# A change to a kernel

A Trainium2 kernel in raw Bass. Each change is traced through the code before it is run; then its result is given, and at the end why.

## The inputs

From the reference program:

~~~python
kernel_name = 'mk_metaformer_d1_conv_nhwc512_7bcb44'
~~~

The reference program's inputs, by name, type and shape:

~~~text
x: float32 [64, 14, 14, 512]
L0_conv_Wu: float32 [512, 1024]
L0_conv_bu: float32 [1024]
L0_conv_Wv: float32 [512, 1024]
L0_conv_bv: float32 [1024]
L0_conv_Wo: float32 [1024, 512]
L0_conv_bo: float32 [512]
L0_conv_rpe_pos_w: float32 [2, 512]
L0_conv_rpe_pos_b: float32 [512]
L0_conv_rpe_w1: float32 [512, 512]
L0_conv_rpe_b1: float32 [512]
L0_conv_rpe_w2: float32 [512, 512]
L0_conv_rpe_b2: float32 [512]
L0_conv_rpe_w3: float32 [512, 512]
L0_conv_rpe_b3: float32 [512]
L0_conv_rpe_out_w: float32 [512, 1024]
L0_conv_rpe_out_b: float32 [1024]
L0_ffn_fc1_w: float32 [2048, 512]
L0_ffn_fc1_b: float32 [2048]
L0_ffn_fc2_w: float32 [256, 2048]
L0_ffn_fc2_b: float32 [256]
~~~

## The kernel

This version passes the check below. Parts that the changes do not touch are left out, as marked.

~~~python
from contextlib import ExitStack
import numpy as np
import concourse.bass as bass
from concourse import mybir
F32 = mybir.dt.float32
F32R = mybir.dt.float32r
U32 = mybir.dt.uint32
ALU = mybir.AluOpType
ACT = mybir.ActivationFunctionType
P = 128
IMAGES, SIDE = 64, 14
POS = SIDE * SIDE
HALF = POS // 2
ROWS_HALF = SIDE // 2
TOKENS = IMAGES * POS
TILES = TOKENS // P
E = 512
EC = E // P
D = 1024
DC = D // P
HID = 2048
HC = HID // P
LL = E // 2
LC = LL // P
REL = 2 * SIDE - 1
NREL = REL * REL
W_REL = -(-NREL // 4) * 4
OT = -(-NREL // P)
CC = 16
CHUNKS = D // CC
VC = P
V_PIECES = 4
FIRST_PIECES = (0, 20, 40, 58, IMAGES)
MORE_PIECES = tuple(range(0, IMAGES + 1, IMAGES // V_PIECES))
TROWS = ROWS_HALF + SIDE
GT = 4
GROUPS = -(-TILES // GT)
# ... lines 38 to 40 left out
def rel_mlp(nc, d, env):
    L = 4
    HW = W_REL // 2
    PIECE = 2048
    W1_BANKS = LC * HID // 512
    with ExitStack() as ctx:
        sb = lambda n, s, t=F32: ctx.enter_context(nc.sbuf_tensor(n, s, t))
        sem = lambda n: ctx.enter_context(nc.semaphore(n))
# ... lines 49 to 55 left out
        H = [[sb(f"mlp_h{p}{i}", [P, EC, OT * P], F32R) for p in ("hi", "lo")] for i in range(2)]
        relu_sq = sb("mlp_relu_sq", [P, 2, 2, W_REL])
        relu, sq = relu_sq[:, 0], relu_sq[:, 1]
        T = sb("mlp_T", [P, OT * P])
        R = sb("mlp_R", [1, W_REL])
# ... lines 61 to 64 left out
        banks = [ctx.enter_context(nc.psum_tensor(f"mlp_ps{i}", [P, 512], F32)) for i in range(8)]
# ... lines 66 to 83 left out
        SPLIT_AT = {(0, 1): 0, (1, 1): 1, (2, 0): 2, (2, 1): 3, (2, 3): 4}
# ... lines 85 to 122 left out
        def _(pe):
            def three(out, a, b, first, last):
                for i, (p, q) in enumerate(((0, 0), (0, 1), (1, 0))):
                    mm = nc.tensor.matmul(out, a[p], b[q], start=(first and i == 0), stop=(last and i == 2))
                return mm
            pe.wait_ge(pos_loaded, 48)
            for l in range(L):
                if l:
                    pe.wait_ge(w_lo, l)
                for m in range(EC):
# ... lines 133 to 138 left out
                    for n in range(2):
# ... lines 140 to 142 left out
                        for k in range(EC):
                            if m == 0 and n == 0:
                                pe.wait_ge(lo_ready, EC * (l - 1) + k + 1)
                            three(out[n], [t[:, k, c] for t in w[(l - 1) % 2]], [half(t[:, k, 0:W_REL], n) for t in H[(l - 1) % 2]],
                                  k == 0, False)
                        if m == 0 and n == 0:
                            if l == 1:
                                pe.wait_ge(ones_set, 1)
# ... lines 151 to 163 left out
            for t in range(OT):
                for n in range(2):
# ... lines 166 to 170 left out
                    for k in range(EC):
                        if t == 0 and n == 0:
                            pe.wait_ge(lo_ready, EC * (L - 1) + k + 1)
                        mm = three(banks[2 * (t % 3) + n][:], [p[:, k, t * P:(t + 1) * P] for p in H[(L - 1) % 2]],
# ... lines 175 to 185 left out
            for k in range(EC):
                pe.wait_ge(fc1_loaded[k % 2], 16 * (k // 2 + 1))
                for r in range(LC):
                    if fed[k, r]:
                        for n in range(HID // 512):
                            mm = nc.tensor.matmul(banks[HID // 512 * r + n][:], interp[:, k, r * P:(r + 1) * P], fc1[k % 2][:, n * 512:(n + 1) * 512],
                                                  start=not fed[:k, r].any(), stop=(k == last_fed[r]))
                            if k == last_fed[r]:
                                mm.then_inc(w1_prod, 1)
# ... lines 195 to 197 left out
        def _(act):
            for l in range(L):
                if l:
                    for n in range(2):
                        act.wait_ge(summed, 2 * (l - 1) + n + 1)
                        if l > 1 and n == 0:
                            act.wait_ge(prod, 2 * EC * l)
                        nc.scalar.activation(half(R, n), banks[6 + n][0:1, 0:HW], ACT.Sqrt, scale=1.0 / E).then_inc(rooted, 1)
# ... lines 206 to 240 left out
        def _(pool):
            for n, i in enumerate(SPLIT_AT.values()):
                pool.wait_ge(w_hi, n + 1)
                nc.gpsimd.tensor_tensor(pieces[i][2], stage[i], pieces[i][1].bitcast(F32), ALU.subtract).then_inc(w_lo, 1)
        @block.vector
        def _(dve):
# ... lines 247 to 251 left out
            for l in range(L):
                for m in range(EC):
# ... lines 254 to 257 left out
                    dve.wait_ge(squared, use + 1)
                    if m == 0 and l:
                        dve.wait_ge(summed, 2 * l)
                    elif m:
# ... lines 262 to 282 left out
def values(nc, d, env):
    with ExitStack() as ctx:
        sb = lambda n, s, t=F32: ctx.enter_context(nc.sbuf_tensor(n, s, t))
        sem = lambda n: ctx.enter_context(nc.semaphore(n))
# ... lines 287 to 299 left out
        psT = [ctx.enter_context(nc.psum_tensor(f"psTA{i}", [P, E], F32)) for i in range(2)]
        psV = [[ctx.enter_context(nc.psum_tensor(f"psVA{i}{n}", [P, 512], F32)) for n in range(2)] for i in range(2)]
        b_loaded, const_set = sem("bv_loaded"), sem("constA")
        WU_AFTER = 4
        WU_PARTS = EC
# ... lines 305 to 311 left out
        PAIRS = TILES // 2
        def tiles_of(piece):
            return -(-FIRST_PIECES[piece + 1] * POS // P)
        def before_pair(piece):
            return min((tiles_of(piece) + 6) // 2, PAIRS)
        def first_pair(step):
            for s in range(2):
                step(0, s, True)
        def more_pairs(eng, step, lo, hi):
            with eng.Fori(lo, hi) as j:
                for s in range(2):
                    step(j, s, False)
        @block.sync
        def _(sp):
            def load(j, s, first):
                sp.wait_ge(normed, 2 * j + s - 1)
                sp.dma_start(x[s][:], d["x"][bass.ds((2 * j + s) * P, P), :]).then_inc(x_loaded[s], 16)
            def first_v(piece):
                stored = tiles_of(piece)
                for s in range(2):
                    sp.wait_ge(v_stored[s], 16 * ((stored + 1 - s) // 2))
                load_v(sp, nc, env, 0, 0, piece, FIRST_PIECES)
            b = d["L0_conv_bv"]
            sp.dma_start(bvb[:], bass.AP(b.tensor, 0, [[0, P], [1, D]])).then_inc(b_loaded, 16)
            def first_wu(half):
                if half:
                    sp.wait_ge(wu_lo, WU_PARTS // 2)
                src = d["L0_conv_Wu"].rearrange("(k p) n -> p k n", p=P)[:, half * EC // 2:(half + 1) * EC // 2, :]
                sp.dma_start(wu_stage, src).then_inc(wu_staged, 16)
            def first_x():
                sp.wait_ge(wu_lo, WU_PARTS)
                sp.dma_start(in_pairs(env.x, GT), token_pairs(d["x"], 0, GT)).then_inc(env.x_loaded, 16)
# ... lines 344 to 362 left out
        def _(pool):
            nc.gpsimd.memset(minus_half[:], -0.5).then_inc(const_set, 1)
            pool.wait_ge(const_set, 1)
            def root(j, s, first):
                pool.wait_ge(var_ready, 2 * j + s + 1)
                if not first:
                    pool.wait_ge(normed, 2 * j + s - 1)
                nc.gpsimd.tensor_tensor(rstd[s][:], var[s][:], minus_half[:], ALU.pow).then_inc(rstd_ready, 1)
# ... lines 371 to 387 left out
        def _(dve):
            def norm(j, s, first):
                t = 2 * j + s
                dve.wait_ge(x_loaded[s], 16 * (j + 1) if not first else 16)
                nc.vector.bn_stats(stat[s][:], x[s][:]).then_inc(chain, 1)
                dve.wait_ge(chain, t + 1)
# ... lines 394 to 397 left out
                dve.wait_ge(rstd_ready, t + 1)
                if not first:
                    dve.wait_ge(turned, t - 1)
                nc.vector.tensor_scalar(xn[s][:], x[s][:], mv[s][:, 0:1], rstd[s][:], ALU.subtract, ALU.mult).then_inc(normed, 1)
            def low(j, s, first):
                t = 2 * j + s
                dve.wait_ge(hi_ready, t + 1)
                if not first:
                    dve.wait_ge(v_prod, t - 1)
                nc.vector.tensor_tensor(xtl[s][:], psT[s][:], xth[s][:].bitcast(F32), ALU.subtract).then_inc(lo_ready, 1)
            def bias(j, s, first):
                t = 2 * j + s
                dve.wait_ge(v_prod, t + 1)
                if not first:
                    dve.wait_ge(v_stored[s], 16 * j)
                for n in range(2):
                    c = slice(n * 512, (n + 1) * 512)
                    nc.vector.tensor_tensor(v[s][:, c], psV[s][n][:], bvb[:, c], ALU.add).then_inc(v_pre, 1)
# ... lines 416 to 434 left out
        def _(pe):
            def turn(j, s, first):
                t = 2 * j + s
                pe.wait_ge(normed, t + 1)
                if not first:
                    pe.wait_ge(lo_ready, t - 1)
                for k in range(EC):
                    mm = nc.tensor.transpose(psT[s][:, k * P:(k + 1) * P], xn[s][:, k * P:(k + 1) * P], ident[:])
                mm.then_inc(turned, 1)
            def project(j, s, first):
                t = 2 * j + s
                pe.wait_ge(lo_ready, t + 1)
                if not first:
                    pe.wait_ge(v_pre, 2 * (t - 1))
                parts = [(xth[s], wvh), (xth[s], wvl), (xtl[s], wvh)]
                for n in range(2):
                    for k in range(EC):
                        for i, (a, b) in enumerate(parts):
                            mm = nc.tensor.matmul(psV[s][n][:], a[:, k * P:(k + 1) * P], b[:, k, n * 512:(n + 1) * 512],
                                                  start=(k == 0 and i == 0), stop=(k == EC - 1 and i == 2))
                mm.then_inc(v_prod, 1)
            turn(0, 0, True)
            turn(0, 1, True)
            project(0, 0, True)
            turn(1, 0, False)
            project(0, 1, True)
            turn(1, 1, False)
            with pe.Fori(1, PAIRS - 1) as j:
                for s in range(2):
                    project(j, s, False)
                    turn(j + 1, s, False)
            for s in range(2):
                project(PAIRS - 1, s, False)
        @block.scalar
        def _(act):
            def high(j, s, first):
                t = 2 * j + s
                act.wait_ge(turned, t + 1)
                if not first:
                    act.wait_ge(v_prod, t - 1)
                nc.scalar.copy(xth[s][:], psT[s][:]).then_inc(hi_ready, 1)
            def silu(j, s, first):
                t = 2 * j + s
                act.wait_ge(v_pre, 2 * (t + 1))
                nc.scalar.activation(v[s][:], v[s][:], ACT.Silu).then_inc(v_act, 1)
                act.wait_ge(v_act, t + 1)
                act.dma_start(env.v_dram[bass.ds(t * P, P), :], v[s][:]).then_inc(v_stored[s], 16)
            high(0, 0, True)
            high(0, 1, True)
            with act.Fori(1, PAIRS) as j:
                for s in range(2):
                    high(j, s, False)
                    silu(j - 1, s, False)
            for s in range(2):
                silu(PAIRS - 1, s, False)
            for s in range(2):
                act.wait_ge(v_stored[s], 16 * PAIRS)
def load_v(sp, nc, env, j, s, piece, bounds=MORE_PIECES):
    b0, b1 = bounds[piece:piece + 2]
    for kh in range(2):
        src = env.v_dram.rearrange("(b q) c -> q b c", q=POS)[
            kh * HALF:(kh + 1) * HALF, b0:b1, bass.ds((2 * j + s) * VC, VC)]
        sp.dma_start(env.v[s][:, kh, b0:b1, :], src).then_inc(env.v_loaded[s], 16)
def load_T(sp, nc, env, n, par):
    for p in range(ROWS_HALF):
        src = env.a_rows[bass.ds(n, 1), p]
        sp.dma_start(env.T[par][p * SIDE:(p + 1) * SIDE].rearrange("q (r s) c -> q r (s c)", r=TROWS),
                     src.rearrange("o q r f -> (o q) r f")).then_inc(env.T_loaded[par], 16)
def token_pairs(rows, g, nt):
    return rows[bass.ds(g * GT * P, nt * P), :].rearrange("(t p e) c -> p t (e c)", p=P, e=2)
def in_pairs(t, nt):
    return t[:, 0:nt, :].rearrange("p (t e) c -> p t (e c)", e=2)
def convolve(nc, d, env):
    VCH = D // VC
    TPV = VC // CC
    HQ = CC // 2
    BANKS = HQ // 2
    with ExitStack() as ctx:
        sb = lambda n, s, t=F32: ctx.enter_context(nc.sbuf_tensor(n, s, t))
        sem = lambda n: ctx.enter_context(nc.semaphore(n))
        env.v.append(sb("vB1", [HALF, 2, IMAGES, VC]))
        v, T, v_loaded, T_loaded = env.v, env.T, env.v_loaded, env.T_loaded
        y = [sb(f"yB{i}", [P, HQ, POS]) for i in range(2)]
        ps = [ctx.enter_context(nc.psum_tensor(f"psB{i}", [P, 512], F32)) for i in range(2 * BANKS)]
        y_stored = [sem(f"yB_stored{i}") for i in range(2)]
        bank_ready, out_dve, out_act = sem("bank_ready"), sem("y_out_dve"), sem("y_out_act")
        block = ctx.enter_context(nc.Block())
        @block.sync
        def _(sp):
            def store_y(n, par):
                for h in range(2):
                    dst = env.y_dram.rearrange("(n h q) (b p) -> n h b q p", h=2, q=HQ, p=POS)[bass.ds(n, 1), h]
                    sp.dma_start(dst.rearrange("o b q p -> (o b) q p"), y[par][h * IMAGES:(h + 1) * IMAGES]).then_inc(y_stored[par], 16)
            def chunk(j, s, tt, first, last):
                n = 2 * TPV * j + TPV * s + tt
                if not (first and n < 2):
                    sp.wait_ge(bank_ready, BANKS * (n - 1))
                    load_T(sp, nc, env, n, tt % 2)
                if 2 <= tt < 2 + V_PIECES:
                    if s == 0:
                        load_v(sp, nc, env, j, 1, tt - 2)
                    elif not last:
                        load_v(sp, nc, env, j + 1, 0, tt - 2)
                if not (first and n < 2):
                    sp.wait_ge(out_dve, BANKS // 2 * (n - 1))
                    sp.wait_ge(out_act, BANKS // 2 * (n - 1))
                    store_y(n - 2, tt % 2)
            for s in range(2):
                for tt in range(TPV):
                    chunk(0, s, tt, True, False)
            with sp.Fori(1, VCH // 2 - 1) as j:
                for s in range(2):
                    for tt in range(TPV):
                        chunk(j, s, tt, False, False)
            for s in range(2):
                for tt in range(TPV):
                    chunk(VCH // 2 - 1, s, tt, False, True)
            for n in (CHUNKS - 2, CHUNKS - 1):
                sp.wait_ge(out_dve, BANKS // 2 * (n + 1))
                sp.wait_ge(out_act, BANKS // 2 * (n + 1))
                store_y(n, n % 2)
            for s in range(2):
                sp.wait_ge(y_stored[s], 16 * CHUNKS)
        @block.tensor
        def _(pe):
            def chunk(j, s, tt, first):
                n = 2 * TPV * j + TPV * s + tt
                par = tt % 2
                if tt == 0:
                    pe.wait_ge(v_loaded[s], 2 * V_PIECES * 16 * (j + 1))
                pe.wait_ge(T_loaded[par], ROWS_HALF * 16 * (TPV * j + TPV // 2 * s + tt // 2 + 1))
                for h in range(2):
                    for qq in range(BANKS):
                        bank = ps[par * BANKS + qq]
                        if h == 0 and not (first and n < 2):
                            pe.wait_ge(out_dve if qq % 2 == 0 else out_act, BANKS // 2 * (n - 2) + qq // 2 + 1)
                        for q in (2 * qq, 2 * qq + 1):
                            for kh in range(2):
                                c = h * HQ + q
                                mm = nc.tensor.matmul(bank[h * IMAGES:(h + 1) * IMAGES, (q % 2) * POS:(q % 2 + 1) * POS],
                                                      v[s][:, kh, :, tt * CC + c],
                                                      T[par][:, kh * HALF:kh * HALF + POS, c],
                                                      start=(kh == 0), stop=(kh == 1))
                        if h == 1:
                            mm.then_inc(bank_ready, 1)
            for s in range(2):
                for tt in range(TPV):
                    chunk(0, s, tt, True)
            with pe.Fori(1, VCH // 2) as j:
                for s in range(2):
                    for tt in range(TPV):
                        chunk(j, s, tt, False)
        def evacuate(eng, copy, done, odd):
            def chunk(j, s, tt, first):
                n = 2 * TPV * j + TPV * s + tt
                par = tt % 2
                if not (first and n < 2):
                    eng.wait_ge(y_stored[par], 32 * (TPV * j + TPV // 2 * s + tt // 2))
                for qq in range(odd, BANKS, 2):
                    eng.wait_ge(bank_ready, BANKS * n + qq + 1)
                    copy(y[par][:, 2 * qq:2 * qq + 2, ::-1],
                         ps[par * BANKS + qq][:, 0:2 * POS].rearrange("p (q n) -> p q n", q=2)).then_inc(done, 1)
            for s in range(2):
                for tt in range(TPV):
                    chunk(0, s, tt, True)
            with eng.Fori(1, VCH // 2) as j:
# ... lines 601 to 604 left out
        def _(dve):
            evacuate(dve, nc.vector.tensor_copy, out_dve, 0)
        @block.scalar
        def _(act):
            evacuate(act, nc.scalar.copy, out_act, 1)
def groups(nc, d, env):
    G = GT * P
    GP = G // 2
    YR, HR = 4, 3
    with ExitStack() as ctx:
        sb = lambda n, s, t=F32: ctx.enter_context(nc.sbuf_tensor(n, s, t))
        psum = lambda n: ctx.enter_context(nc.psum_tensor(n, [P, 512], F32))
        sem = lambda n: ctx.enter_context(nc.semaphore(n))
# ... lines 618 to 642 left out
        stats2, means2, var2_ready, rstd2_ready = sem("stats2"), sem("means2"), sem("var2_ready"), sem("rstd2_ready")
        xn_ready, turned, xth_ready, xtl_ready, bo_added = (sem(n) for n in ("xn_ready", "turned", "xth_ready", "xtl_ready", "bo_added"))
        u_prod, u_ready, z_made, zh_ready, zl_ready, wo_used, acc_ready = (
            sem(n) for n in ("u_prod", "u_ready", "z_made", "zh_ready", "zl_ready", "wo_used", "acc_ready"))
        x1_ready, xn2_ready, s_ready, r_ready = (sem(n) for n in ("x1_ready", "xn2_ready", "s_ready", "r_ready"))
        ll_prod, llh_ready, lll_ready = sem("ll_prod"), sem("llh_ready"), sem("lll_ready")
        h_prod, h_act, hl_ready, h_used = sem("h_prod"), sem("h_act"), sem("hl_ready"), sem("h_used")
        s4_ready, rest_ready, lln_ready, out_ready = sem("s4_ready"), sem("rest_ready"), sem("lln_ready"), sem("out_ready")
        warmed, col_set = sem("warmed"), sem("col_set")
        staged = [sem(f"w_staged{i}") for i in range(2)]
        w_hi, w_lo = sem("w_hi"), sem("w_lo")
        block = ctx.enter_context(nc.Block())
        x_rows = d["x"]
        out_rows = d["out"]
        CONSTS = 4
        pieces = []
        for src, (hi, lo) in ((d["L0_conv_Wo"], env.wo), (env.w1_dram, env.w1), (d["fc2_wT"], env.w2)):
            src = src.rearrange("(k p) n -> p k n", p=P)
            for i in range(2):
                k = slice(i * src.shape[1] // 2, (i + 1) * src.shape[1] // 2)
                pieces.append((src[:, k, :], hi[:, k, :], lo[:, k, :]))
        WO = 2
        def stage(i):
            k = pieces[i][0].shape[1]
            return (x1, r)[i % 2].rearrange("p i c -> p (i c)").rearrange("p (k n) -> p k n", k=k)
        def tiles(g):
            return max(0, min(GT, TILES - GT * g)) if g >= 0 else 0
        def iterations(eng, step):
            for g in range(3):
                step(g, tiles(g), tiles(g - 1), tiles(g - 2), tiles(g + 1), g)
            with eng.Fori(3, GROUPS - 2) as g:
                step(g, GT, GT, GT, GT, 3)
            for g in range(GROUPS - 2, GROUPS + 2):
                step(g, tiles(g), tiles(g - 1), tiles(g - 2), tiles(g + 1), 3)
        @block.sync
        def _(sp):
            def load_constants():
                for t, name in ((bu, "bu"), (b1, "b1")):
                    sp.dma_start(t[:], d[name]).then_inc(const_loaded, 16)
                for t, name, n in ((bo, "L0_conv_bo", E), (b2, "L0_ffn_fc2_b", LL)):
                    sp.dma_start(t[:], bass.AP(d[name].tensor, 0, [[0, P], [1, n]])).then_inc(const_loaded, 16)
            def load_x(g, nt):
                sp.dma_start(in_pairs(x, nt), token_pairs(x_rows, g, nt)).then_inc(x_loaded, 16)
            def load_y(g, m, nt):
                sp.dma_start(y[:, m % YR, 0:nt * P], env.y_dram[m * P:(m + 1) * P, bass.ds(g * G, nt * P)]).then_inc(y_loaded[m % YR], 16)
            for i, (src, _, _) in enumerate(pieces):
                if i == WO:
                    load_constants()
                    for m in range(YR):
                        load_y(0, m, GT)
                if i >= 2:
                    sp.wait_ge(w_lo, i - 1)
                sp.dma_start(stage(i), src).then_inc(staged[i % 2], 16)
            def step(g, cur, prev, last, nxt, age):
                if last:
                    sp.wait_ge(out_ready, GT // 2 * (g - 2) + last // 2)
                    sp.dma_start(token_pairs(out_rows, g - 2, last), in_pairs(r, last)).then_inc(out_stored, 16)
                if cur:
                    for m in range(YR, DC):
                        sp.wait_ge(z_made, DC * g + m - YR + 1)
                        load_y(g, m, cur)
                if nxt:
                    for m in range(YR):
                        sp.wait_ge(z_made, DC * g + m + YR + 1)
                        load_y(g + 1, m, nxt)
                    sp.wait_ge(bo_added, GT * g + cur)
                    load_x(g + 1, nxt)
            iterations(sp, step)
            sp.wait_ge(out_stored, 16 * GROUPS)
        @block.gpsimd
        def _(pool):
            nc.gpsimd.memset(minus_half[:], -0.5).then_inc(half_set, 1)
            pool.wait_ge(half_set, 1)
            def first_norm(g, nt):
                pool.wait_ge(var1_ready, g + 1)
                nc.gpsimd.tensor_tensor(rstd1[:, 0:nt], var1[:, 0:nt], minus_half[:, 0:nt], ALU.pow).then_inc(rstd1_ready, 1)
            first_norm(0, GT)
            pool.wait_ge(const_loaded, 16 * CONSTS)
            def step(g, cur, prev, last, nxt, age):
                if prev:
                    pool.wait_ge(var2_ready, g)
                    nc.gpsimd.tensor_tensor(rstd2[:, 0:prev], var2[:, 0:prev], minus_half[:, 0:prev], ALU.pow).then_inc(rstd2_ready, 1)
                for i in range(GT):
                    if i % 2 and i < prev:
                        pool.wait_ge(s_ready, GT * (g - 1) + i + 1)
                        if age >= 2:
                            pool.wait_ge(rest_ready, g - 1)
                        nc.gpsimd.tensor_tensor(s4[:, i // 2, :], s[:, i - 1, :], s[:, i, :], ALU.add).then_inc(s4_ready, 1)
                    if i < cur:
                        if i == 0:
                            pool.wait_ge(xn_ready, GT * g + cur)
                            if age == 0:
                                pool.wait_ge(w_lo, len(pieces) - 1)
                        if prev:
                            pool.wait_ge(r_ready, GT * (g - 1) + i + 1)
                        nc.gpsimd.tensor_tensor(x1[:, i, :], x[:, i, :], bo[:], ALU.add).then_inc(bo_added, 1)
                if nxt:
                    first_norm(g + 1, nxt)
            iterations(pool, step)
        @block.tensor
        def _(pe):
            def turn(g, i, age):
                pe.wait_ge(xn_ready, GT * g + i + 1)
                if age:
                    pe.wait_ge(x1_ready, GT * (g - 1) + i + 1)
                for k in range(EC):
                    mm = nc.tensor.transpose(acc[i][:, k * P:(k + 1) * P], xn[:, i, k * P:(k + 1) * P], ident[:])
                mm.then_inc(turned, 1)
            def three(out, a, b, first, last):
                for i, (p, q) in enumerate(((0, 0), (0, 1), (1, 0))):
                    mm = nc.tensor.matmul(out, a[p], b[q], start=(first and i == 0), stop=(last and i == 2))
                return mm
            def step(g, cur, prev, last, nxt, age):
                n, pairs = cur * P, prev * P // 2
                def make_u(m):
                    if m == 0:
                        pe.wait_ge(xtl_ready, GT * g + cur)
                    if m >= 2:
                        pe.wait_ge(u_ready, DC * g + m - 1)
                    elif age >= 2:
                        pe.wait_ge(h_act, 2 * HC * (g - 1))
                    for k in range(EC):
                        c = slice(m * P, (m + 1) * P)
                        mm = three(work[m % 2][:, 0:n], [w[:, k, c] for w in env.wu], [t[:, k, 0:n] for t in (xth, xtl)],
                                   k == 0, k == EC - 1)
                    mm.then_inc(u_prod, 1)
                def make_ll():
                    pe.wait_ge(s4_ready, GT // 2 * (g - 1) + prev // 2)
                    if age >= 2:
                        pe.wait_ge(lln_ready, g - 1)
                    for t in range(prev // 2):
                        for c in range(LC):
                            mm = nc.tensor.transpose(ffn[1][:, c * GP + t * P:c * GP + (t + 1) * P],
                                                     s4[:, t, c * P:(c + 1) * P], ident[:])
                    mm.then_inc(ll_prod, 1)
                def use_z(q):
                    if age == 0 and q == 0:
                        pe.wait_ge(w_lo, WO)
                    pe.wait_ge(zl_ready, DC * g + q + 1)
                    for i in range(cur):
                        t = slice(i * P, (i + 1) * P)
                        mm = three(acc[i][:], [z[:, q % 2, t] for z in (zh, zl)], [w[:, q, :] for w in env.wo], q == 0, q == DC - 1)
                        if q == DC - 1:
                            mm.then_inc(acc_ready, 1)
                        elif i == cur - 1:
                            mm.then_inc(wo_used, 1)
                def make_h(m):
                    if age == 1 and m == 0:
                        pe.wait_ge(w_lo, len(pieces))
                    if m == 0:
                        pe.wait_ge(lll_ready, g)
                    if m >= 2:
                        pe.wait_ge(h_act, 2 * (HC * (g - 1) + m - 1))
                    elif cur:
                        pe.wait_ge(u_ready, DC * g + DC - 1 + m)
                    else:
# ... lines 799 to 804 left out
                def use_h(q):
                    pe.wait_ge(hl_ready, HC * (g - 1) + q + 1)
                    for t in range(prev // 2):
                        c = slice(t * P, (t + 1) * P)
                        mm = three(ffn[t][:, 0:LL], [h[:, q % HR, c] for h in (hh, hl)], [w[:, q, :] for w in env.w2],
                                   q == 0, q == HC - 1)
                    mm.then_inc(h_used, 1)
                for m in range(DC):
                    if cur:
                        make_u(m)
                    if prev and m == DC - 1:
                        make_ll()
                    if cur and m >= 1:
                        use_z(m - 1)
                if prev:
                    make_h(0)
                    make_h(1)
                if cur:
                    use_z(DC - 1)
                for m in range(2, HC):
                    if m >= HC - GT and m - (HC - GT) < nxt:
                        turn(g + 1, m - (HC - GT), True)
                    if prev:
# ... lines 828 to 836 left out
        def _(act):
            def high(g, i):
                act.wait_ge(turned, GT * g + i + 1)
                nc.scalar.copy(xth[:, :, i * P:(i + 1) * P], acc[i][:].rearrange("p (k t) -> p k t", k=EC)).then_inc(xth_ready, 1)
            def split_high(i):
                act.wait_ge(staged[i % 2], 16 * (i // 2 + 1))
                nc.scalar.copy(pieces[i][1], stage(i)).then_inc(w_hi, 1)
# ... lines 844 to 849 left out
            def high_ll(g, pairs):
                act.wait_ge(ll_prod, g)
                nc.scalar.copy(llh[:, :, 0:pairs], ffn[1][:].rearrange("p (c t) -> p c t", c=LC)[:, :, 0:pairs]).then_inc(llh_ready, 1)
            def step(g, cur, prev, last, nxt, age):
                n, pairs = cur * P, prev * P // 2
                if cur:
                    for m in range(DC):
                        act.wait_ge(u_prod, DC * g + m + 1)
                        if age or m >= 2:
                            act.wait_ge(zl_ready, DC * g + m - 1)
                        nc.scalar.activation(u[:, m % 2, 0:n], work[m % 2][:, 0:n], ACT.Silu, bias=bu[:, m:m + 1]).then_inc(u_ready, 1)
                        if age == 0 and WO + m < len(pieces):
                            split_high(WO + m)
                if prev:
                    high_ll(g, pairs)
                    nc.scalar.activation(warm[:, 1:2], half_col[:], ACT.Gelu).then_inc(warmed, 1)
                for m in range(HC):
                    if m >= HC - GT and m - (HC - GT) < nxt:
                        high(g + 1, m - (HC - GT))
                    if prev:
                        act.wait_ge(h_prod, HC * (g - 1) + m + 1)
                        if age >= 2 or m >= 2:
                            act.wait_ge(hl_ready, HC * (g - 1) + m - 1)
                        if age >= 2 or m >= HR:
                            act.wait_ge(h_used, HC * (g - 1) + m - HR + 1)
                        for dst in (hf[:, m % 2, 0:pairs], hh[:, m % HR, 0:pairs]):
                            nc.scalar.activation(dst, work[m % 2][:, 0:pairs], ACT.Gelu, bias=b1[:, m:m + 1]).then_inc(h_act, 1)
                if nxt:
                    nc.scalar.activation(warm[:, 0:1], half_col[:], ACT.Silu).then_inc(warmed, 1)
            iterations(act, step)
        @block.vector
        def _(dve):
            def statistics(g, lo, hi, src, stat, done):
                for i in range(lo, hi):
                    nc.vector.bn_stats(stat[:, i, :], src[:, i, :]).then_inc(done, 1)
            def variances(g, nt, stat, stats, mv, means, var, eps, done):
                dve.wait_ge(stats, GT * g + nt)
                nc.vector.memset(step_in[:], 0.0)
                for i in range(nt):
                    nc.vector.bn_aggr(mv[:, i, :], stat[:, i, :]).then_inc(means, 1)
                dve.wait_ge(means, GT * g + nt)
                nc.vector.tensor_scalar(var[:, 0:nt], mv[:, 0:nt, 1], eps, None, ALU.add).then_inc(done, 1)
            def norm(i):
                nc.vector.tensor_scalar(xn[:, i, :], x[:, i, :], mv1[:, i, 0:1], rstd1[:, i:i + 1],
                                        ALU.subtract, ALU.mult).then_inc(xn_ready, 1)
            def low(g, i):
                dve.wait_ge(xth_ready, GT * g + i + 1)
                t = slice(i * P, (i + 1) * P)
                nc.vector.tensor_tensor(xtl[:, :, t], acc[i][:].rearrange("p (k t) -> p k t", k=EC),
                                        xth[:, :, t].bitcast(F32), ALU.subtract).then_inc(xtl_ready, 1)
            def second_norm(g, i, age):
                if age >= 2 and i == 0:
                    dve.wait_ge(s4_ready, GT // 2 * g)
                if i == 0:
                    dve.wait_ge(rstd2_ready, g + 1)
                    if age >= 2:
                        dve.wait_ge(out_stored, 16 * g)
                nc.vector.tensor_scalar(r[:, i, :], x1[:, i, :], mv2[:, i, 0:1], rstd2[:, i:i + 1],
                                        ALU.subtract, ALU.mult).then_inc(xn2_ready, 1)
                dve.wait_ge(xn2_ready, GT * g + i + 1)
                even_odd = r[:, i, :].rearrange("p (c e) -> p c e", e=2)
                nc.vector.tensor_tensor(s[:, i, :], even_odd[:, :, 0], even_odd[:, :, 1], ALU.add).then_inc(s_ready, 1)
                dve.wait_ge(s_ready, GT * g + i + 1)
                nc.vector.tensor_tensor(r[:, i, :], r[:, i, :], x1[:, i, :], ALU.add).then_inc(r_ready, 1)
            dve.wait_ge(x_loaded, 16)
            statistics(0, 0, GT, x, stat1, stats1)
            variances(0, GT, stat1, stats1, mv1, means1, var1, LN1_EPS, var1_ready)
            dve.wait_ge(rstd1_ready, 1)
            for i in range(GT):
                norm(i)
            def split_low(i):
                dve.wait_ge(w_hi, i + 1)
                nc.vector.tensor_tensor(pieces[i][2], stage(i), pieces[i][1].bitcast(F32), ALU.subtract).then_inc(w_lo, 1)
            for i in range(GT):
                low(0, i)
            for i in range(WO):
                split_low(i)
            nc.vector.memset(half_col[:], 0.5).then_inc(col_set, 1)
            dve.wait_ge(const_loaded, 16 * CONSTS)
            nc.vector.tensor_scalar(b2[:], b2[:], 0.5, None, ALU.mult).then_inc(b2_halved, 1)
            dve.wait_ge(b2_halved, 1)
            def next_norm(g, nt, stage):
                if stage in (0, 1):
                    if stage == 0:
                        dve.wait_ge(x_loaded, 16 * (g + 1))
                    statistics(g, 2 * stage, min(2 * stage + 2, nt), x, stat1, stats1)
                elif stage == 2:
                    variances(g, nt, stat1, stats1, mv1, means1, var1, LN1_EPS, var1_ready)
                else:
                    if stage == 3:
                        dve.wait_ge(rstd1_ready, g + 1)
                        dve.wait_ge(turned, GT * g)
                    for i in range(2 * (stage - 3), min(2 * (stage - 3) + 2, nt)):
                        norm(i)
            def first_sum(g, i):
                dve.wait_ge(acc_ready, GT * g + i + 1)
                dve.wait_ge(bo_added, GT * g + i + 1)
                nc.vector.tensor_tensor(x1[:, i, :], acc[i][:], x1[:, i, :], ALU.add).then_inc(x1_ready, 1)
            NORM_AT = (4, 5, 6, 8, 9)
            def add_sum(g, t):
                blocks = r[:, 2 * t:2 * t + 2, :].rearrange("p e (c w) -> p e c w", w=2)
                add = lln[:, t, :].unsqueeze(1).unsqueeze(3).broadcast_to([P, 2, LL, 2])
                nc.vector.tensor_tensor(blocks, blocks, add, ALU.add).then_inc(out_ready, 1)
            def step(g, cur, prev, last, nxt, age):
                n, pairs = cur * P, prev * P // 2
                for m in range(DC):
                    if m < last // 2:
                        if m == 0:
                            dve.wait_ge(lln_ready, g - 1)
                            dve.wait_ge(r_ready, GT * (g - 2) + last)
                        add_sum(g - 2, m)
                    if cur:
                        dve.wait_ge(u_ready, DC * g + m + 1)
                        dve.wait_ge(y_loaded[m % YR], 16 * (DC // YR * g + m // YR + 1))
                        z = u[:, m % 2, 0:n]
                        nc.vector.tensor_tensor(z.rearrange("c (t e p) -> c t e p", e=2, p=P), z.rearrange("c (t e p) -> c t e p", e=2, p=P),
                                                y[:, m % YR, 0:n].rearrange("c (t p e) -> c t e p", e=2, p=P), ALU.mult).then_inc(z_made, 1)
                        dve.wait_ge(z_made, DC * g + m + 1)
                        if m >= 2:
                            dve.wait_ge(wo_used, (DC - 1) * g + m - 1)
                        elif age:
                            dve.wait_ge(acc_ready, GT * g)
                        nc.vector.tensor_copy(zh[:, m % 2, 0:n], z).then_inc(zh_ready, 1)
                        dve.wait_ge(zh_ready, DC * g + m + 1)
                        nc.vector.tensor_tensor(zl[:, m % 2, 0:n], z, zh[:, m % 2, 0:n].bitcast(F32), ALU.subtract).then_inc(zl_ready, 1)
                        if age == 0 and WO + m < len(pieces):
                            split_low(WO + m)
                    if prev:
                        if 0 < m < 3:
                            dve.wait_ge(x1_ready, GT * (g - 1) + prev)
                            statistics(g - 1, 2 * m - 2, min(2 * m, prev), x1, stat2, stats2)
                            if m == 2:
                                variances(g - 1, prev, stat2, stats2, mv2, means2, var2, LN2_EPS, var2_ready)
                        elif 3 <= m < 3 + prev:
                            second_norm(g - 1, m - 3, age)
                        if m == DC - 1:
                            dve.wait_ge(llh_ready, g)
                            nc.vector.tensor_tensor(lll[:, :, 0:pairs], ffn[1][:].rearrange("p (c t) -> p c t", c=LC)[:, :, 0:pairs],
                                                    llh[:, :, 0:pairs].bitcast(F32), ALU.subtract).then_inc(lll_ready, 1)
                            if last:
                                dve.wait_ge(out_ready, GT // 2 * (g - 1))
                            for t in range(prev // 2):
                                ins = nc.vector.scalar_tensor_tensor(out=lln[:, t, :], in0=s4[:, t, :], scalar=-0.25, in1=b2[:],
                                                                     op0=ALU.mult, op1=ALU.add)
                            ins.then_inc(rest_ready, 1)
                for m in range(HC):
                    if prev:
                        dve.wait_ge(h_act, 2 * (HC * (g - 1) + m + 1))
                        if age >= 2 or m >= HR:
                            dve.wait_ge(h_used, HC * (g - 1) + m - HR + 1)
                        nc.vector.tensor_tensor(hl[:, m % HR, 0:pairs], hf[:, m % 2, 0:pairs], hh[:, m % HR, 0:pairs].bitcast(F32),
                                                ALU.subtract).then_inc(hl_ready, 1)
                    if m < cur:
                        first_sum(g, m)
                    if nxt and m in NORM_AT:
                        next_norm(g + 1, nxt, NORM_AT.index(m))
                    if m >= HC - GT and m - (HC - GT) < nxt:
                        low(g + 1, m - (HC - GT))
                if prev:
                    dve.wait_ge(h_used, HC * g)
                    dve.wait_ge(rest_ready, g)
                    for t in range(prev // 2):
                        ins = nc.vector.scalar_tensor_tensor(out=lln[:, t, :], in0=ffn[t][:, 0:LL], scalar=0.5, in1=lln[:, t, :],
                                                             op0=ALU.mult, op1=ALU.add)
                    ins.then_inc(lln_ready, 1)
            iterations(dve, step)
def metaformer(nc, d):
    env = Env()
    env.a_dram = nc.dram_tensor("rel_kernel", [CHUNKS, NREL, CC], F32).ap()
    env.v_dram = nc.dram_tensor("v_scratch", [TOKENS, D], F32).ap()
    env.y_dram = nc.dram_tensor("y_scratch", [D, TOKENS], F32).ap()
    env.a_rows = bass.AP(env.a_dram.tensor, 0, [[NREL * CC, CHUNKS], [REL * CC, ROWS_HALF], [CC, SIDE], [REL * CC, TROWS], [1, SIDE * CC]])
    env.w1_dram = nc.dram_tensor("w1_scratch", [LL, HID], F32).ap()
    with ExitStack() as ctx:
        sem = lambda n: ctx.enter_context(nc.semaphore(n))
        env.a_stored, env.w1_stored = sem("a_stored"), sem("w1_stored")
        env.v_loaded, env.T_loaded = ([sem(f"{n}_loaded{i}") for i in range(2)] for n in ("v", "T"))
        env.x_loaded = sem("x_loaded")
        env.xA_loaded = [sem(f"xA_loaded{i}") for i in range(2)]
        parts = lambda n, s, **side: [ctx.enter_context(nc.sbuf_tensor(f"{n}_{part}", s, F32R, **side)) for part in ("hi", "lo")]
        env.ident = ctx.enter_context(nc.sbuf_tensor("ident", [P, P], F32, side="right"))
        with ExitStack() as first:
            shared = env.shared = first.enter_context(nc.sbuf_tensor("v_chunk0", [P, 2 * IMAGES * VC], F32))
            place = lambda at, n: shared[:, at:at + n]
            env.a_tile = place(0, OT * D).rearrange("p (t n) -> p t n", n=D)
            env.w1_tile = place(OT * D, LC * HID).rearrange("p (i n) -> p i n", n=512)
            env.wv_stage = place(OT * D + LC * HID, EC * D).rearrange("p (k n) -> p k n", n=D)
            env.fc1_place = place(OT * D + LC * HID + EC * D, HID)
            env.v = [shared[0:HALF, :].rearrange("p (h b c) -> p h b c", h=2, c=VC)]
            with ExitStack() as second:
                env.wv = [second.enter_context(nc.sbuf_tensor(n, [P, EC, D], F32R)) for n in ("wv_hi", "wv_lo")]
                env.xA = [second.enter_context(nc.sbuf_tensor(f"xA{i}", [P, E], F32)) for i in range(2)]
                rel_mlp(nc, d, env)
                env.x = ctx.enter_context(nc.sbuf_tensor("x", [P, GT, E], F32, side="right"))
                env.wu = parts("wu", [P, EC, D], side="right")
                env.T = [first.enter_context(nc.sbuf_tensor(f"T{i}", [HALF, TROWS * SIDE, CC], F32, side="right")) for i in range(2)]
                values(nc, d, env)
            convolve(nc, d, env)
        env.wo = parts("wo", [P, DC, E])
        env.w1, env.w2 = parts("w1", [P, LC, HID]), parts("w2", [P, HC, LL])
        groups(nc, d, env)
def interpolation():
    at = np.linspace(0.0, 1.0, E, dtype=np.float32) * np.float32(LL - 1)
    i0 = np.clip(np.floor(at).astype(np.int32), 0, LL - 2)
    w = at - i0.astype(np.float32)
    interp = np.zeros((E, LL), np.float32)
    interp[np.arange(E), i0] = np.float32(1.0) - w
    interp[np.arange(E), i0 + 1] = w
    return interp
def constants():
    c = {"ident": np.eye(P, dtype=np.float32)}
    c["half_interpT"] = interpolation() * np.float32(0.5)
    away = (SIDE - 1 - np.arange(REL)).astype(np.float32)
    di, dj = np.meshgrid(away, away, indexing="ij")
    c["rel_pos"] = np.pad(np.stack([di.ravel(), dj.ravel(), np.ones(NREL, np.float32)]), ((0, 0), (0, W_REL - NREL)))
    g = np.float32(0.999) ** (np.abs(di) + np.abs(dj)).ravel()
    gamma = np.zeros(OT * P, np.float32)
    gamma[:NREL] = g
    c["rel_gamma"] = np.ascontiguousarray(gamma.reshape(OT, P).T)
    return c
def kernel(**inputs):
# ... lines 1071 to 1081 left out
    d = {n: nc.dram_tensor("in_" + n, a.shape, mybir.dt.from_np(a.dtype), kind="ExternalInput").ap() for n, a in arrays.items()}
    d["out"] = nc.dram_tensor("out", (TOKENS, E), F32, kind="ExternalOutput").ap()
# ... lines 1084 to 1087 left out
~~~

## The check

Each version is built for the chip and then run in the instruction-level simulator with its race detector on. The run must end, and the outputs must be finite and agree with the reference within bounds. A version can fail by a data race, a semaphore race, a deadlock, NaN or inf, wrong values, a read of memory that it has not written, or a refusal by the build. The simulator fills memory that was never written with NaN and refuses most reads of bytes that still belong to an earlier tile. The race detector takes semaphore waits and drains, with what follows from them, as order. Queue order serves between TensorE's matmuls and transposes, except in the row-tile case below; on another engine it does not order a compute instruction's write after an earlier compute instruction's read, whatever the distance. It also counts as data races, when nothing orders them, two engines on one PSUM bank and 32-partition quadrant, reads included; two matmuls from different row tiles of one tiling mode into one bank and quadrant; and two Pool instructions in which different Q7 cores both read or both write the same 16 partitions, the cores being counted from each operand's start partition. A wait on an engine's compute instruction covers its earlier compute instructions. Most reads of SBUF or PSUM bytes last written under another tensor's name are refused, padding included.

## Change 1, to the kernel above

~~~diff
--- before.py
+++ after.py
@@ -509,6 +509,7 @@
     TPV = VC // CC
     HQ = CC // 2
     BANKS = HQ // 2
+    EARLY = 2
     with ExitStack() as ctx:
         sb = lambda n, s, t=F32: ctx.enter_context(nc.sbuf_tensor(n, s, t))
         sem = lambda n: ctx.enter_context(nc.semaphore(n))
@@ -532,13 +533,16 @@
                     load_T(sp, nc, env, n, tt % 2)
                 if 2 <= tt < 2 + V_PIECES:
                     if s == 0:
-                        load_v(sp, nc, env, j, 1, tt - 2)
+                        if not (first and tt - 2 < EARLY):
+                            load_v(sp, nc, env, j, 1, tt - 2)
                     elif not last:
                         load_v(sp, nc, env, j + 1, 0, tt - 2)
                 if not (first and n < 2):
                     sp.wait_ge(out_dve, BANKS // 2 * (n - 1))
                     sp.wait_ge(out_act, BANKS // 2 * (n - 1))
                     store_y(n - 2, tt % 2)
+            for piece in range(EARLY):
+                load_v(sp, nc, env, 0, 1, piece)
             for s in range(2):
                 for tt in range(TPV):
                     chunk(0, s, tt, True, False)
@@ -946,6 +950,7 @@
                 dve.wait_ge(bo_added, GT * g + i + 1)
                 nc.vector.tensor_tensor(x1[:, i, :], acc[i][:], x1[:, i, :], ALU.add).then_inc(x1_ready, 1)
             NORM_AT = (4, 5, 6, 8, 9)
+            FIRST_NORM_AT = {5: (0, 1), 6: (2,), 7: (3, 4)}
             def add_sum(g, t):
                 blocks = r[:, 2 * t:2 * t + 2, :].rearrange("p e (c w) -> p e c w", w=2)
                 add = lln[:, t, :].unsqueeze(1).unsqueeze(3).broadcast_to([P, 2, LL, 2])
@@ -974,6 +979,9 @@
                         nc.vector.tensor_tensor(zl[:, m % 2, 0:n], z, zh[:, m % 2, 0:n].bitcast(F32), ALU.subtract).then_inc(zl_ready, 1)
                         if age == 0 and WO + m < len(pieces):
                             split_low(WO + m)
+                        if age == 0 and m in FIRST_NORM_AT:
+                            for stage_of_norm in FIRST_NORM_AT[m]:
+                                next_norm(g + 1, nxt, stage_of_norm)
                     if prev:
                         if 0 < m < 3:
                             dve.wait_ge(x1_ready, GT * (g - 1) + prev)
@@ -1001,7 +1009,7 @@
                                                 ALU.subtract).then_inc(hl_ready, 1)
                     if m < cur:
                         first_sum(g, m)
-                    if nxt and m in NORM_AT:
+                    if nxt and age and m in NORM_AT:
                         next_norm(g + 1, nxt, NORM_AT.index(m))
                     if m >= HC - GT and m - (HC - GT) < nxt:
                         low(g + 1, m - (HC - GT))
~~~

### Trace

1. The hunks, in order.
 - `EARLY = 2` in `convolve`: a Python constant.
 - `chunk` on sync: for `first` and `s == 0`, pieces 0 and 1 of `load_v(..., j, 1, ...)` are skipped. This touches `v[1]` (`vB1`) and `v_loaded[1]`.
 - Before sync's first chunk: `load_v(sp, nc, env, 0, 1, piece)` for pieces 0 and 1. It reads `v_dram`, writes `vB1` and increments `v_loaded[1]`.
 - `FIRST_NORM_AT = {5: (0, 1), 6: (2,), 7: (3, 4)}` in `groups`, on the vector engine.
 - In the vector `step`, in the `DC` loop at age 0: `next_norm(g + 1, nxt, ...)` at m = 5, 6, 7. It touches `x`, `stat1`, `mv1`, `var1`, `xn` and waits on `x_loaded`, `rstd1_ready`, `turned`.
 - In the `HC` loop the old call now also needs `age`, so g = 0 drops out there.

2. Does the `v_loaded[1]` count still close? Each `load_v` issues two DMAs of 16. The first chunk now has pieces 0 and 1 early (64), then pieces 2 and 3 at tt = 4 and 5 (64), for 128 in all. The tensor engine at j = 0, s = 1 waits for `2 * V_PIECES * 16 * (j + 1)` = 128, the full sum, so every transfer has landed. For j = 1, `first` is False and all four pieces load. The count holds.

3. Are the early loads' source and destination free? The source `v_dram` is complete: the scalar queue ends `values` with `act.wait_ge(v_stored[s], 16 * PAIRS)`, with PAIRS = 49, before its block ends. `vB1` is new in `convolve`. Its bytes may have belonged to tensors of `values`, so the old delay through `bank_ready` is gone and the end of the `values` block must give the order. `groups` stands behind a boundary of the same kind, the end of `convolve`'s block, when sync issues `sp.dma_start(stage(i), src)` for i = 0 with no wait. How the block end is built is not printed, so this stays a small residual risk, not a finding.

4. Does the moved normalisation keep its stage order? At g = 0, `step(0, 4, 0, 0, 4, 0)` runs: cur = 4, prev = 0, nxt = 4, age = 0. Stages 0 and 1 run at m = 5, stage 2 at m = 6, stages 3 and 4 at m = 7. The `HC` loop is skipped for age 0, so each stage runs once and the increments of `stats1`, `means1` and `xn_ready` keep their totals.

5. What must arrive before stage 0? `next_norm(1, 4, 0)` begins with `dve.wait_ge(x_loaded, 16 * (g + 1))`, here 32. The first 16 come from the load of group 0 (`first_x` in `values`), which `dve.wait_ge(x_loaded, 16)` already consumes. The second 16 come from `load_x(1, 4)` on sync; the printed prologue of sync contains no other `load_x`.

6. When does sync issue `load_x(1, 4)`? In sync's `step` at g = 0, with YR = 4 and DC = 8:
 - for m = 4..7, `sp.wait_ge(z_made, DC * g + m - YR + 1)`: values 1, 2, 3, 4;
 - under `nxt`, for m = 0..3, `sp.wait_ge(z_made, DC * g + m + YR + 1)`: values 5, 6, 7, 8;
 - then `sp.wait_ge(bo_added, GT * g + cur)`: 4;
 - only then `load_x(g + 1, nxt)`.
 These waits stand in program order on one queue, so the load needs `z_made` = 8.

7. Can `bo_added` be met? The pool waits `w_lo` ≥ 5. `split_low` runs twice in the prologue and at m = 0..3 of the `DC` loop, reaching 6 at m = 3. That wait closes by m = 5 and is not the obstacle.

8. Where does `z_made` stand when the vector engine reaches stage 0? Each trip of the `DC` loop adds one with the `z` multiply, before the new call. After m = 5 it is 6. The vector engine then blocks on `x_loaded` ≥ 32. Sync passes 5 and 6, issues the loads of y blocks 0 and 1 for group 1, and blocks on `z_made` ≥ 7. That seventh increment is the vector multiply at m = 6, behind the blocked wait. Neither can move, on any schedule.

9. Does another route break the cycle? `z_made` is incremented only by the vector multiply, and `x_loaded` is reached only through `load_x`. The old call sat in the `HC` loop at m = 4, after all eight multiplies, which left sync free to reach `load_x`. The left-out lines of `groups` are declarations, and those of the tensor and scalar steps cannot issue a sync-queue load.

10. Weighing: the early V loads look sound, with a residual dependence on the block boundary. The early normalisation waits at m = 5 for a load that sync issues only after the multiply of m = 7. This is certain on every schedule and is met in group 0. The forecast is that the run stops with the vector engine on `x_loaded` and sync on `z_made`.

Verdict before the run: it deadlocks (chance of passing: 2 in 100).

### Result

The version deadlocked.

~~~text
DeadlockException: Deadlock detected!
simulate(): machine quiescent with 51 timeline(s) still parked — deadlock:
  core 0 I-5329: parked on SemWait { wait: SyncWait { sync_type: semaphore, id: 189, ant_name: Some("z_made"), wait_mode: sem_ge_imm, wait_value: Some(7), wait_reg: None }, receive_overhead_ns: 0 }
  core 0 I-5528: parked on SemWait { wait: SyncWait { sync_type: semaphore, id: 176, ant_name: Some("var1_ready"), wait_mode: sem_ge_imm, wait_value: Some(2), wait_reg: None }, receive_overhead_ns: 35 }
  core 0 I-5851: parked on SemWait { wait: SyncWait { sync_type: semaphore, id: 191, ant_name: Some("zl_ready"), wait_mode: sem_ge_imm, wait_value: Some(7), wait_reg: None }, receive_overhead_ns: 29 }
[cut]
~~~

## Trying a fix

Steps 6 and 8 found this cycle. Sync's parked wait is `z_made` ≥ 7; the pool's `var1_ready` ≥ 2 follows, and the vector engine's `x_loaded` line is cut. Group 1's x load must precede that wait; `bo_added` ≥ 4 alone frees `x`.

~~~diff
--- before.py
+++ after.py
@@ -707,9 +707,13 @@
                         load_y(g, m, cur)
                 if nxt:
+                    if age == 0:
+                        sp.wait_ge(bo_added, GT * g + cur)
+                        load_x(g + 1, nxt)
                     for m in range(YR):
                         sp.wait_ge(z_made, DC * g + m + YR + 1)
                         load_y(g + 1, m, nxt)
-                    sp.wait_ge(bo_added, GT * g + cur)
-                    load_x(g + 1, nxt)
+                    if age:
+                        sp.wait_ge(bo_added, GT * g + cur)
+                        load_x(g + 1, nxt)
             iterations(sp, step)
             sp.wait_ge(out_stored, 16 * GROUPS)
~~~

At g = 0 sync now needs only `z_made` ≥ 4 and `bo_added` ≥ 4. The latter rests on `w_lo` ≥ 5, reached at m = 2, so the load precedes stage 0 at m = 5. The pool's `xn_ready` wait still orders the old reads of `x`, and each group loads once. The remaining risks are the left-out lines and the block boundary under the early V loads; both look small. Chance of passing: 88 in 100.

The patched version passed the check.

The pass confirms that the early load of group 1 breaks the cycle with the new norm stages kept at m = 5, 6 and 7; the patched version was not run on a chip. It is a cure. It gives up the lead of group 1's first four y loads in group 0, which now queue behind `bo_added` and the x load. Starting stage 0 at m = 7, after the eighth multiply, would also break the cycle by the printed lines; it was not run.

## Why change 1 failed

The rule is that a queue passes its waits in program order, so a DMA behind a wait needs all that the wait needs. It comes from the order of `sp.wait_ge` and `load_x` in sync's `step`. Before the change `next_norm` ran in the `HC` loop, after all eight multiplies. A chip would hang too: the Trainium skill's page "Debugging Trainium Hangs" names unsatisfiable semaphore waits as a cause.

The trace in hindsight. The forecast was right. Step 8, with steps 5 and 6, decided it.

Step 4 is false in "The `HC` loop is skipped for age 0": only its `next_norm` call is skipped, and the 16 trips still run `first_sum` and `low`. Step 9 is false in "`x_loaded` is reached only through `load_x`": `first_x` adds the first 16, as step 5 says; only the second 16 needs `load_x`.

Step 9's account of the left-out lines was a guess, and so was step 3's appeal to `stage(i)`, whose buffers are declared in left-out lines. The patched version keeps the early V loads and passes, so step 3's doubt closes for the simulator only.

To carry over. When a wait on a DMA's semaphore is moved earlier in a consumer's loop, list what the issuing queue must pass before that DMA, and check that no such wait needs an increment which the consumer makes after the moved wait.
